# A change to a kernel

A Trainium2 kernel in raw Bass. Each change is traced through the code before it is run; then its result is given, and at the end why.

## The inputs

The reference program's inputs, by name, type and shape:

~~~text
x: float32 [1250, 768]
src: int32 [41250]
dst: int32 [41250]
L0_gnn_W_fc: float32 [64, 64]
L0_gnn_attn_l: float32 [12, 64]
L0_gnn_attn_r: float32 [12, 64]
L0_gnn_W_res: float32 [64, 64]
L0_mix_w_qkv: float32 [768, 2304]
L0_mix_w_proj: float32 [768, 768]
L0_mix_b_proj: float32 [768]
L0_ffn_Wg: float32 [3, 768]
L0_ffn_W1: float32 [3, 768, 384]
L0_ffn_b1: float32 [3, 384]
L0_ffn_W2: float32 [3, 384, 768]
L0_ffn_b2: float32 [3, 768]
L1_gnn_W: float32 [768, 768]
L1_gnn_b: float32 [768]
L1_mix_W_qkv: float32 [768, 2304]
L1_mix_b_qkv: float32 [2304]
L1_mix_W_proj: float32 [768, 768]
L1_mix_b_proj: float32 [768]
L1_ffn_ln1_g: float32 [768]
L1_ffn_ln1_b: float32 [768]
L1_ffn_qkv_w: float32 [768, 2304]
L1_ffn_qkv_b: float32 [2304]
L1_ffn_proj_w: float32 [768, 768]
L1_ffn_proj_b: float32 [768]
L1_ffn_ln2_g: float32 [768]
L1_ffn_ln2_b: float32 [768]
L1_ffn_gate_w: float32 [768, 8]
L1_ffn_w1: float32 [8, 768, 384]
L1_ffn_b1: float32 [8, 384]
L1_ffn_w2: float32 [8, 384, 768]
L1_ffn_b2: float32 [8, 768]
~~~

## The kernel

This version passes the check below. Parts that the changes do not touch are left out, as marked.

~~~python
from contextlib import ExitStack
import concourse.bass as bass
# ... lines 3 to 8 stand in the diff
ACT = mybir.ActivationFunctionType
AX_X = mybir.AxisListType.X
P = 128
N = 1250
D = 768
KT = D // P
TT = 125
NT = N // TT
H = 12
E = 41250
EG = 3
ES = E // (TT * EG)
CHUNKS = ((0, 418), (418, 416), (834, 416))
# ... lines 22 to 26 left out
def wide(ap, n):
    return ap.unsqueeze(1).broadcast_to([ap.shape[0], n, ap.shape[1]])
def stage_constants(nc, g):
    g.new_stage()
    with nc.Block() as block:
        filled = g.sem("const_filled")
        done = g.sem("const_done")
        @block.gpsimd
        def _(pool):
            pool.memset(g.ident[:, :], 0.0).then_inc(filled, 1)
            pool.memset(g.ones[:, :], 1.0).then_inc(filled, 1)
            pool.memset(g.pair_mask[:, :], 0.0).then_inc(filled, 1)
            pool.memset(g.eps5[:, :], LN_EPS).then_inc(filled, 1)
            pool.wait_ge(filled, 4)
            pool.affine_select(out=g.ident[:, :], in_=g.ident[:, :], compare_op=ALU.not_equal, fill=1.0,
                               base=0, pattern=[[-1, P]], channel_multiplier=1).then_inc(done, 1)
        @block.vector
        def _(dve):
            dve.wait_ge(filled, 4)
            dve.memset(g.pair_mask[0:64, 0:64], 1.0).then_inc(done, 1)
            dve.memset(g.pair_mask[64:128, 64:128], 1.0).then_inc(done, 1)
def stage_adjacency(nc, g, src, dst):
    g.new_stage()
    with ExitStack() as c:
# ... lines 51 to 63 left out
        before = g.sb(c, "before", [NT, NT], F32)
# ... lines 65 to 74 left out
        made = g.sem("adj_ids_made")
        floats = g.sem("adj_floats")
        turned = g.sem("adj_turned")
        vec = g.sem("adj_vec")
        cnt = g.sem("adj_cumulative")
        ranged = g.sem("adj_ranges_stored")
        hots = g.sem("adj_onehots")
        used = g.sem("adj_onehots_used")
        counted = g.sem("adj_counted")
        staged_s = g.sem("adj_staged")
        turned_t = g.sem("adj_counts_turned")
# ... lines 86 to 91 stand in the diff
            def _(sp):
                for n, e in ((0, src), (1, dst)):
                    sp.dma_start(edge_rows[:, n], e.rearrange("(r g e) -> r g e", g=EG, e=TT)).then_inc(loaded, 16)
                sp.wait_ge(vec, 12)
                sp.dma_start(loop_row[0:1, :], loop_i[:, :]).then_inc(ranged, 16)
            @block.gpsimd
            def _(pool):
                pool.iota(node_ids[:, :], pattern=[[1, N]], base=0, channel_multiplier=0).then_inc(made, 1)
                pool.iota(tile_ids[:, 0], pattern=[[1, ES]], base=1, channel_multiplier=0).then_inc(made, 1)
                pool.iota(tile_ids[:, 1], pattern=[[-1, ES]], base=ES, channel_multiplier=0).then_inc(made, 1)
                pool.iota(block_lo_i[:, 0:1], pattern=[[0, 1]], base=0, channel_multiplier=TT).then_inc(made, 1)
                pool.iota(block_lo_i[:, 1:2], pattern=[[0, 1]], base=TT, channel_multiplier=TT).then_inc(made, 1)
                pool.memset(before[:, :], 1.0).then_inc(made, 1)
                pool.memset(zeros[:, :], 0.0).then_inc(made, 1)
                pool.wait_ge(made, 7)
                pool.affine_select(out=before[:, :], in_=before[:, :], compare_op=ALU.is_gt, fill=0.0,
                                   base=0, pattern=[[1, NT]], channel_multiplier=-1).then_inc(made, 1)
# ... lines 109 to 114 stand in the diff
                    pool.wait_ge(mask_kept, b + 1)
            @block.vector
            def _(dve):
                dve.wait_ge(loaded, 32)
                dve.tensor_copy(edge_f[:, :, :, :], edge_rows[:, :, :, :]).then_inc(floats, 1)
                dve.wait_ge(floats, 1)
                dve.tensor_reduce(tile_range[:, 0:1], edge_f[:, 1].rearrange("r g e -> r (g e)"), AX_X, ALU.min).then_inc(floats, 1)
                dve.tensor_reduce(tile_range[:, 1:2], edge_f[:, 1].rearrange("r g e -> r (g e)"), AX_X, ALU.max).then_inc(floats, 1)
                dve.wait_ge(made, 8)
                dve.tensor_copy(node_ids16[:, :], node_ids[:, :]).then_inc(vec, 1)
                dve.tensor_copy(tile_idf[:, :, :], tile_ids[:, :, :]).then_inc(vec, 1)
                dve.tensor_copy(block_lo[:, :], block_lo_i[:, :]).then_inc(vec, 1)
                dve.wait_ge(turned, 1)
                dve.tensor_copy(edge_cols[:, 0], ps[0][0:TT, 0:ES * EG].rearrange("p (g r) -> p g r", g=EG)).then_inc(vec, 1)
                dve.tensor_copy(edge_cols[:, 1], ps[1][0:TT, 0:ES * EG].rearrange("p (g r) -> p g r", g=EG)).then_inc(vec, 1)
                dve.wait_ge(turned, 2)
# ... lines 131 to 135 left out
                dve.scalar_tensor_tensor(out=touches[:, :], in0=range_rows[:, 1], scalar=block_lo[:, 0:1],
                                         in1=touches[:, :], op0=ALU.is_ge, op1=ALU.mult).then_inc(vec, 1)
                dve.wait_ge(vec, 9)
                dve.tensor_tensor(range_rows[:, :, :], tile_idf[:, :, :], wide(touches[:, :], 2), ALU.mult).then_inc(vec, 1)
                dve.wait_ge(vec, 10)
                dve.tensor_reduce(first_last[:, 0:2], range_rows[:, :, :], AX_X, ALU.max).then_inc(vec, 1)
                dve.wait_ge(vec, 11)
                dve.tensor_scalar(first_last[:, 2:3], first_last[:, 1:2], -1.0, float(ES), ALU.mult, ALU.add).then_inc(cnt, 1)
# ... lines 144 to 146 left out
                dve.tensor_tensor(first_last[:, 4:5], first_last[:, 0:1], first_last[:, 3:4], ALU.subtract).then_inc(cnt, 1)
                dve.wait_ge(cnt, 3)
                dve.tensor_scalar(first_last[:, 5:6], first_last[:, 4:5], 1.0, None, ALU.max).then_inc(cnt, 1)
                dve.wait_ge(turned, 3)
                dve.tensor_copy(loop_f[:, 0:1], ps[4][0:NT, 0:1]).then_inc(cnt, 1)
                dve.wait_ge(cnt, 5)
                dve.tensor_tensor(loop_f[:, 1:2], loop_f[:, 0:1], first_last[:, 5:6], ALU.add).then_inc(cnt, 1)
                dve.tensor_tensor(loop_f[:, 2:3], first_last[:, 3:4], loop_f[:, 0:1], ALU.subtract).then_inc(cnt, 1)
# ... lines 155 to 157 left out
                dve.sem_inc(used, SLOTS)
                with dve.Fori(0, NT) as b:
                    lo = dve.value_load(loop_row[0:1, bass.ds(b * 3, 1)], min_val=0, max_val=ES * NT - 1)
                    hi = dve.value_load(loop_row[0:1, bass.ds(b * 3 + 1, 1)], min_val=1, max_val=ES * NT)
                    shift = dve.value_load(loop_row[0:1, bass.ds(b * 3 + 2, 1)], min_val=-ES * NT, max_val=ES)
                    with dve.Fori(lo, hi) as i:
                        t = nc.s_assert_within(dve.snap(i + shift), 0, ES - 1)
                        slot = dve.snap(i % SLOTS)
                        dve.wait_ge(used, i + 1)
                        for e in range(EG):
                            dve.tensor_scalar(hot_dst[:, bass.ds(slot, 1), e].squeeze(1), node_ids16[:, bass.ds(b * TT, TT)],
                                              edge_cols[:, 1, e, bass.ds(t, 1)], None, ALU.is_equal)
                            op = dve.tensor_scalar(hot_src[:, bass.ds(slot, 1), e].squeeze(1), node_ids16[:, :],
                                                   edge_cols[:, 0, e, bass.ds(t, 1)], None, ALU.is_equal)
                        op.then_inc(hots, 1)
            @block.scalar
            def _(act):
                act.sem_inc(kept, 1)
                with act.Fori(0, NT) as b:
                    act.wait_ge(counted, b + 1)
                    act.wait_ge(masked_s, b + 1)
                    for n, (c0, w) in enumerate(CHUNKS):
                        op = act.activation(staged[:, c0:c0 + w], ps[n][0:TT, 0:w], ACT.Copy)
                    op.then_inc(staged_s, 1)
                    act.wait_ge(turned_t, b + 1)
                    for j0, j1 in ((0, 4), (4, 8), (8, 10)):
                        op = act.activation(g.counts_T[:, j0:j1, bass.ds(b * TT, TT)],
                                            ps[4 + j0 // 4][0:TT, 0:(j1 - j0) * TT].rearrange("p (j d) -> p j d", j=j1 - j0), ACT.Copy)
                    op.then_inc(kept, 1)
            @block.tensor
            def _(pe):
                pe.wait_ge(floats, 1)
                for n in range(2):
                    for k in range(EG):
                        op = pe.transpose(ps[n][0:TT, k * ES:(k + 1) * ES], edge_f[:, n, k], g.ident[0:ES, 0:ES])
                op.then_inc(turned, 1)
                pe.wait_ge(floats, 3)
                for n in range(2):
                    op = pe.matmul(ps[2 + n][0:NT, 0:ES], tile_range[:, n:n + 1].broadcast_to([ES, NT]), g.ident[0:ES, 0:ES],
                                   start=True, stop=True)
                op.then_inc(turned, 1)
                pe.wait_ge(cnt, 4)
                pe.matmul(ps[4][0:NT, 0:1], before[:, :], first_last[:, 5:6], start=True, stop=True).then_inc(turned, 1)
                pe.wait_ge(vec, 12)
                pe.wait_ge(ranged, 16)
                with pe.Fori(0, NT) as b:
# ... lines 204 to 223 left out
                    pe.wait_ge(kept, b + 1)
# ... lines 225 to 228 left out
def stage_load(nc, g, x):
    g.new_stage()
    with ExitStack() as c:
        x_rows = g.sb(c, "x_rows", [TT, NT, D], F32)
        loaded = [g.sem(f"x_loaded{i}") for i in range(NT)]
        turned = g.sem("x_turned")
        kept = g.sem("x_kept")
        ps = g.psum
        with nc.Block() as block:
# ... lines 238 to 242 left out
            def _(pe):
                for t in range(NT):
                    pe.wait_ge(loaded[t], 16)
                    if t >= 4:
                        pe.wait_ge(kept, t - 3)
# ... lines 248 to 259 left out
def stage_store(nc, g, out, add=None):
    g.new_stage()
    with ExitStack() as c:
        rows = g.sb(c, "out_rows", [TT, 2, D], F32)
        turned = g.sem("out_turned")
        kept = g.sem("out_kept")
        whole = g.sem("out_whole")
        stored = [g.sem(f"out_stored{i}") for i in range(2)]
        ps = g.psum
# ... lines 269 to 299 left out
def stage_norm(nc, g, name, src, dst, gamma=None, beta=None):
    g.new_stage()
    with ExitStack() as c:
# ... lines 303 to 307 left out
        summed = g.sem(f"{name}_summed")
# ... lines 309 to 313 left out
        inverted = g.sem(f"{name}_inverted")
        scaled = g.sem(f"{name}_scaled")
        gb_loaded = g.sem(f"{name}_gb_loaded")
        ps = g.psum
        n_ch = len(CHUNKS)
        with nc.Block() as block:
# ... lines 320 to 337 left out
            def _(act):
# ... lines 339 to 350 left out
                def to_std(n):
# ... lines 352 to 355 left out
                    act.activation(std[:, n % 2, 0:w], ps[3 + n][:, 0:w], ACT.Sqrt, bias=g.eps5[:, 0:1],
                                   scale=1.0 / D).then_inc(rooted, 1)
# ... lines 358 to 385 left out
def stage_gat_project(nc, g, W):
    g.new_stage()
    with ExitStack() as c:
# ... lines 389 to 396 left out
        turned = g.sem("gatp_turned")
        kept = g.sem("gatp_kept")
        folded = g.sem("gatp_folded")
        rhs_ready = g.sem("gatp_rhs_ready")
        projected = g.sem("gatp_projected")
# ... lines 402 to 406 left out
        ps = g.psum
# ... lines 408 to 479 left out
def stage_gat_max(nc, g):
    g.new_stage()
    with ExitStack() as c:
# ... lines 483 to 490 left out
        maxed = g.sem("gatm_maxed")
        chain = g.sem("gatm_chain")
        turned = g.sem("gatm_turned")
        row_kept = g.sem("gatm_row_kept")
        stored = g.sem("gatm_stored")
        ps = g.psum
# ... lines 497 to 539 left out
def stage_gat_attend(nc, g):
    g.new_stage()
    with ExitStack() as c:
# ... lines 543 to 545 left out
        low = g.sb(c, "gat_low", [TT, 2, N], F32)
        high = g.sb(c, "gat_high", [TT, 2, N], F32)
        prob = g.sb(c, "gat_prob", [TT, 2, N], F32)
        den = g.sb(c, "gat_den", [P, N], F32)
        inv = g.sb(c, "gat_inv", [P, N], F32)
        agg = den
        ones_s = g.sem("gata_ones")
# ... lines 553 to 563 left out
        ps = g.psum
        n2 = 2 * NT
        with nc.Block() as block:
# ... lines 567 to 585 left out
            def _(act):
                with act.Fori(0, KT) as p:
                    def lower(i):
# ... lines 589 to 591 left out
                        act.activation(low[:, i % 2], v_wide[:, h], ACT.Identity,
                                       bias=g.a1_fifth[:, j, bass.ds(2 * p + h, 1)]).then_inc(low_s, 1)
                    def expo(i):
                        act.wait_ge(high_s, n2 * p + i + 3)
                        act.activation(high[:, i % 2], high[:, i % 2], ACT.Exp).then_inc(exp_s, 1)
# ... lines 597 to 608 left out
            def _(dve):
# ... lines 610 to 613 left out
                with dve.Fori(0, KT) as p:
# ... lines 615 to 623 left out
                    def weigh(i):
                        j = i % NT
                        dve.wait_ge(exp_s, n2 * p + i + 1)
                        dve.wait_ge(used, n2 * p + i + 1)
                        dve.scalar_tensor_tensor(out=prob[:, i % 2], in0=high[:, i % 2], scalar=1.0, in1=g.counts_T[:, j],
                                                 op0=ALU.min, op1=ALU.mult).then_inc(prob_s, 1)
# ... lines 630 to 669 left out
def project_T(pe, banks, w, src):
    for k in range(KT):
        for n, (c0, wd) in enumerate(CHUNKS):
            op = pe.matmul(banks[n][:, 0:wd], w[:, k], src[:, k, c0:c0 + wd], start=(k == 0), stop=(k == KT - 1))
    return op
def stage_mix0(nc, g, w_qkv, src, o_T):
    g.new_stage()
    with ExitStack() as c:
# ... lines 678 to 684 left out
        inv = g.sb(c, "mix0_inv", [P, N], F32)
        ones_s = g.sem("mix0_ones")
        loaded = g.sem("mix0_w_loaded")
        w_used = g.sem("mix0_w_used")
        projected = g.sem("mix0_projected")
        lows = g.sem("mix0_lows")
# ... lines 691 to 696 left out
        done = g.sem("mix0_done")
        ps = g.psum
# ... lines 699 to 772 left out
def stage_linear(nc, g, name, w, bias, src, kt, mt, func, dst=None, add_to=None, scale=1.0, times=None, expert=None):
    g.new_stage()
    with ExitStack() as c:
# ... lines 776 to 780 left out
        bias_loaded = g.sem(f"{name}_bias_loaded")
        bias_s = g.sem(f"{name}_bias_scaled")
        summed = g.sem(f"{name}_summed")
        taken = g.sem(f"{name}_taken")
        added = g.sem(f"{name}_added")
        ps = g.psum
# ... lines 787 to 837 left out
def stage_choose(nc, g, w_gate, src, weight, expert):
    g.new_stage()
    NE = 3
    with ExitStack() as c:
# ... lines 842 to 851 left out
        ps = g.psum
        top, exps, total, inv, prob, is1, is2, nof = (slice(0, 1), slice(1, 4), slice(4, 5), slice(5, 6),
# ... lines 854 to 891 left out
def stage_gcn(nc, g, w_gcn, bias, src, x_T):
    g.new_stage()
    HALF = D // 2
    with ExitStack() as c:
# ... lines 896 to 909 left out
        projected = g.sem("gcn_projected")
        h_s = g.sem("gcn_h_s")
        summed = g.sem("gcn_summed")
        scaled = g.sem("gcn_scaled")
        added = g.sem("gcn_added")
        ps = g.psum
        with nc.Block() as block:
# ... lines 917 to 951 left out
            def _(act):
# ... lines 953 to 956 left out
                for i in range(2 * NT):
                    t, half = i % NT, i // NT
                    act.wait_ge(projected, i + 1)
                    act.activation(h[:, t, half * HALF:(half + 1) * HALF], ps[4 + i % 4][0:TT, 0:HALF], ACT.Copy,
                                   scale=norm_cols[:, t:t + 1]).then_inc(h_s, 1)
            @block.vector
            def _(dve):
                for j in range(NT):
                    own = g.counts_T[:, j, j * TT:(j + 1) * TT]
# ... lines 966 to 983 left out
def stage_mix1(nc, g, w_qkv, b_qkv, src, o_T):
    g.new_stage()
    EPS = 1e-6
    with ExitStack() as c:
# ... lines 988 to 1011 left out
        bias_loaded = g.sem("mix1_bias_loaded")
# ... lines 1013 to 1015 left out
        w_used = g.sem("mix1_w_used")
        projected = g.sem("mix1_projected")
# ... lines 1018 to 1020 left out
        ps = g.psum
        STEPS = 44
        at = {}
        with nc.Block() as block:
            @block.vector
            def _(dve):
                dve.sem_inc(dve_s, 1)
                with dve.Fori(0, KT) as p:
# ... lines 1029 to 1107 left out
                    assert n[0] == STEPS, n[0]
            @block.sync
            def _(sp):
                sp.dma_start(bias_q[:, :], b_qkv[0:D].rearrange("(m f) -> f m", f=P), allow_slow_non_contiguous=True).then_inc(bias_loaded, 16)
                with sp.Fori(0, KT) as p:
                    sp.wait_ge(w_used, p + 1)
                    for n in range(3):
                        sp.dma_start(w[:, :, n], w_qkv.rearrange("(k f) (n m) -> f k n m", f=P, n=3)[:, :, n, bass.ds(p * P, P)]).then_inc(loaded, 16)
                    sp.wait_ge(kv_bias_free, p + 1)
                    for n in range(2):
                        sp.dma_start(bias_kv[:, n], b_qkv.rearrange("(n m) -> n m", n=3)[n + 1:n + 2, bass.ds(p * P, P)].partition_broadcast(TT)).then_inc(kv_bias_loaded, 16)
            @block.gpsimd
            def _(pool):
                pool.memset(eps[:, :], EPS).then_inc(eps_s, 1)
                pool.sem_inc(w_used, 1)
                pool.sem_inc(kv_bias_free, 1)
                with pool.Fori(0, KT) as p:
                    pool.wait_ge(dve_s, STEPS * p + at["kv4"])
                    pool.sem_inc(kv_bias_free, 1)
            @block.tensor
            def _(pe):
                pe.wait_ge(eps_s, 1)
                with pe.Fori(0, KT) as p:
                    pe.wait_ge(loaded, 48 * p + 48)
                    pe.wait_ge(dve_s, STEPS * p + 1)
                    project_T(pe, ps[0:3], w[:, :, 0], src).then_inc(projected, 1)
                    for t in range(NT):
                        for kk in range(KT):
                            op = pe.matmul(ps[3 + t // 2][0:TT, (t % 2) * 256:(t % 2) * 256 + 256],
                                           src[:, kk, t * TT:(t + 1) * TT], w[:, kk, 1:3, :],
                                           start=(kk == 0), stop=(kk == KT - 1))
                        if t % 2:
                            op.then_inc(projected, 1)
                    pe.wait_ge(projected, 6 * p + 6)
                    pe.sem_inc(w_used, 1)
                    def made(name):
                        pe.wait_ge(dve_s, STEPS * p + at[name])
# ... lines 1145 to 1151 left out
                    pe.matmul(ps[4][0:TT, 0:P], col_wide[:, 0], g.ident[:, :], start=True, stop=True).then_inc(pe_s, 1)
# ... lines 1153 to 1158 left out
                    pe.matmul(ps[4][0:TT, 0:P], col_wide[:, 1], g.ident[:, :], start=True, stop=True).then_inc(pe_s, 1)
# ... lines 1160 to 1172 left out
            def _(act):
                act.wait_ge(bias_loaded, 16)
                act.wait_ge(eps_s, 1)
                with act.Fori(0, KT) as p:
                    act.wait_ge(projected, 6 * p + 1)
                    for i, (c0, wd) in enumerate(CHUNKS):
                        act.activation(q[:, c0:c0 + wd], ps[i][:, 0:wd], ACT.Sigmoid, bias=bias_q[:, bass.ds(p, 1)],
                                       accum_out=q_sums[:, i:i + 1]).then_inc(act_s, 1)
                    for b in range(5):
                        act.wait_ge(dve_s, STEPS * p + at[f"kv{b}"])
                        act.activation(k[:, 2 * b:2 * b + 2], k[:, 2 * b:2 * b + 2], ACT.Sigmoid).then_inc(act_s, 1)
                    act.wait_ge(dve_s, STEPS * p + at["comp2"])
                    act.activation(outgoing[:, 3], comp[:, 2], ACT.Exp).then_inc(act_s, 1)
                    act.wait_ge(pe_s, 12 * p + 8)
                    for i, (c0, wd) in enumerate(CHUNKS):
                        op = act.activation(alloc[:, c0:c0 + wd], ps[5 + i][:, 0:wd], ACT.Sigmoid, bias=eps[:, 0:1])
# ... lines 1189 to 1231 stand in the diff
                sp.dma_start(bias_qk[:, :, :], b_qkv[0:2 * D].rearrange("(n m f) -> f n m", f=P, n=2), allow_slow_non_contiguous=True).then_inc(bias_loaded, 16)
                with sp.Fori(0, KT) as p:
# ... lines 1234 to 1369 stand in the diff
    with ExitStack() as c:
        wg = g.sb(c, "gates_w", [P, KT, NE], F32)
        b2_sb = g.sb(c, "gates_b2", [NE, D], F32)
        logit = g.sb(c, "gates_logit", [TT, NT, NE], F32)
        above = g.sb(c, "gates_above", [TT, NT, NE, NE], F32)
        equal = g.sb(c, "gates_equal", [TT, NT, NE, NE], F32)
        lower = g.sb(c, "gates_lower", [TT, NE, NE], F32)
        rank = g.sb(c, "gates_rank", [TT, NT, NE], F32)
        top = g.sb(c, "gates_top", [TT, NT, 3], F32)
        diff = g.sb(c, "gates_diff", [TT, NT, NE], F32)
# ... lines 1380 to 1386 left out
        exped = g.sem("gates_exped")
        gated = g.sem("gates_gated")
        turned = g.sem("gates_turned")
# ... lines 1390 to 1393 left out
        ps = g.psum
        with nc.Block() as block:
# ... lines 1396 to 1403 left out
            def _(pool):
                pool.memset(lower[:, :, :], 1.0).then_inc(lower_s, 1)
                pool.wait_ge(lower_s, 1)
                pool.affine_select(out=lower[:, :, :], in_=lower[:, :, :], compare_op=ALU.is_gt, fill=0.0,
                                   base=0, pattern=[[1, NE], [-1, NE]], channel_multiplier=0).then_inc(lower_s, 1)
            @block.tensor
            def _(pe):
                pe.wait_ge(loaded, 32)
                for t in range(NT):
                    for k in range(KT):
                        op = pe.matmul(ps[0][0:TT, t * NE:(t + 1) * NE], src[:, k, t * TT:(t + 1) * TT], wg[:, k],
# ... lines 1415 to 1417 left out
                for t in range(NT):
                    if t >= 2:
                        pe.wait_ge(row_kept, t - 1)
                    pe.transpose(ps[t % 2][0:NE, 0:TT], gate[:, t], g.ident[0:TT, 0:TT]).then_inc(turned, 1)
# ... lines 1422 to 1429 left out
            def _(act):
                act.wait_ge(diffed, 1)
                act.activation(diff[:, :, :], diff[:, :, :], ACT.Exp).then_inc(exped, 1)
            @block.vector
            def _(dve):
# ... lines 1435 to 1441 left out
                step(dve.tensor_reduce(top[:, :, 0:1], logit[:, :, :], AX_X, ALU.max))
                dve.tensor_tensor(diff[:, :, :], logit[:, :, :], top[:, :, 0:1].broadcast_to([TT, NT, NE]), ALU.subtract).then_inc(diffed, 1)
# ... lines 1444 to 1448 left out
                step(dve.tensor_tensor(equal[:, :, :, :], equal[:, :, :, :], lower[:, :, :].unsqueeze(1).broadcast_to([TT, NT, NE, NE]), ALU.mult))
                step(dve.tensor_tensor(above[:, :, :, :], above[:, :, :, :], equal[:, :, :, :], ALU.add))
                step(dve.tensor_reduce(rank[:, :, :], above[:, :, :, :], AX_X, ALU.add))
                dve.wait_ge(exped, 1)
# ... lines 1453 to 1455 left out
                dve.tensor_tensor(gate[:, :, :], diff[:, :, :], top[:, :, 2:3].broadcast_to([TT, NT, NE]), ALU.mult).then_inc(gated, 1)
                for t in range(NT):
                    dve.wait_ge(turned, t + 1)
# ... lines 1459 to 1464 left out
def stage_experts(nc, g, w1, b1, w2, src, z_T):
    g.new_stage()
    NE, HT = 8, 3
    with ExitStack() as c:
# ... lines 1469 to 1483 left out
        ps = g.psum
        w1_v = w1.rearrange("e (k f) m -> f e k m", f=P)
        w2_v = w2.rearrange("e (k f) m -> f e k m", f=P)
        with nc.Block() as block:
            @block.sync
            def _(sp):
# ... lines 1490 to 1493 left out
                with sp.Fori(1, NE) as e:
                    sp.wait_ge(up, HT * e)
                    sp.dma_start(w1_sb[:, :, :], w1_v[:, bass.ds(e, 1)].squeeze(1)).then_inc(w1_loaded, 16)
                    sp.wait_ge(gated, HT * e)
                    sp.dma_start(gate[:, :], g.gates_dram[bass.ds(e, 1), :].partition_broadcast(P)).then_inc(gate_loaded, 16)
                    sp.wait_ge(down, KT * e + 1)
                    sp.dma_start(w2_sb[:, :, :], w2_v[:, bass.ds(e, 1)].squeeze(1)).then_inc(w2_loaded, 16)
# ... lines 1501 to 1532 left out
            def _(act):
                act.wait_ge(b1_loaded, 16)
                with act.Fori(0, NE) as e:
                    for m in range(HT):
                        act.wait_ge(up, HT * e + m + 1)
                        for n, (c0, wd) in enumerate(CHUNKS):
                            op = act.activation(hid[:, m, c0:c0 + wd], ps[3 * (m % 2) + n][:, 0:wd], ACT.Gelu,
                                                bias=b1_sb[:, bass.ds(e, 1), m:m + 1].squeeze(1))
# ... lines 1541 to 1562 left out
        self.ident = self.sb(ctx, "ident", [P, P], F32)
# ... lines 1564 to 1567 left out
    def sb(self, ctx, name, shape, dt):
        return ctx.enter_context(self.nc.sbuf_tensor(name, shape, dt))
    def sem(self, name):
        s = self.nc.alloc_semaphore(name)
        self.stage_sems.append(s)
        return s
# ... lines 1574 to 1580 left out
def program(nc, x, src, dst, W, out, until=None):
    with ExitStack() as ctx:
# ... lines 1583 to 1608 left out
        with ExitStack() as c:
            o_T = g.sb(c, "o_T", [P, KT, N], F32)
# ... lines 1611 to 1630 left out
        with ExitStack() as c:
            o_T = g.sb(c, "o_T1", [P, KT, N], F32)
# ... lines 1633 to 1639 left out
        with ExitStack() as c:
            o_T = g.sb(c, "o_T2", [P, KT, N], F32)
# ... lines 1642 to 1647 left out
        stage_store(nc, g, out, add=g.z_T)
# ... lines 1649 to 1664 left out
~~~

## The check

Each version is built for the chip and then run in the instruction-level simulator with its race detector on. The run must end, and the outputs must be finite and agree with the reference within bounds. A version can fail by a data race, a semaphore race, a deadlock, NaN or inf, wrong values, a read of memory that it has not written, or a refusal by the build. The simulator fills memory that was never written with NaN and refuses most reads of bytes that still belong to an earlier tile. The race detector takes semaphore waits and drains, with what follows from them, as order. Queue order serves between TensorE's matmuls and transposes, except in the row-tile case below; on another engine it does not order a compute instruction's write after an earlier compute instruction's read, whatever the distance. It also counts as data races, when nothing orders them, two engines on one PSUM bank and 32-partition quadrant, reads included; two matmuls from different row tiles of one tiling mode into one bank and quadrant; and two Pool instructions in which different Q7 cores both read or both write the same 16 partitions, the cores being counted from each operand's start partition. A wait on an engine's compute instruction covers its earlier compute instructions. Most reads of SBUF or PSUM bytes last written under another tensor's name are refused, padding included.

## Change 1, to the kernel above

~~~diff
--- before.py
+++ after.py
@@ -3,6 +3,7 @@
 from concourse import mybir
 F32 = mybir.dt.float32
 F16 = mybir.dt.float16
+F32R = mybir.dt.float32r
 BF16 = mybir.dt.bfloat16
 I32 = mybir.dt.int32
 ALU = mybir.AluOpType
@@ -86,6 +87,7 @@
         kept = g.sem("adj_kept")
         masked_s = g.sem("adj_masked")
         mask_kept = g.sem("adj_mask_kept")
+        mask_turn = g.sem("adj_mask_turn")
         ps = g.psum
         with nc.Block() as block:
             @block.sync
@@ -109,6 +111,7 @@
                 pool.sem_inc(masked_s, 1)
                 with pool.Fori(0, NT) as b:
                     pool.wait_ge(staged_s, b + 1)
+                    pool.sem_inc(mask_turn, 1)
                     pool.tensor_scalar(no_edge_row, staged[:, :], 0.5, -BIG, ALU.is_lt, ALU.mult).then_inc(masked_s, 1)
                     pool.wait_ge(masked_s, b + 2)
                     pool.tensor_copy(g.no_edge[:, bass.ds(b, 1)].squeeze(1), no_edge_row).then_inc(mask_kept, 1)
@@ -1189,43 +1192,52 @@
                     op.then_inc(act_s, 1)
 def stage_attention(nc, g, w_qkv, b_qkv, src, o_T):
     g.new_stage()
-    G = 2
-    GW = G * TT
     STEPS = 2 * NT
-    GROUPS = STEPS // G
+    NC = len(CHUNKS)
+    CH = STEPS * NC
+    MC = NT * NC
     with ExitStack() as c:
         w = g.sb(c, "att_w", [P, KT, 3, P], F32)
         bias_qk = g.sb(c, "att_bias_qk", [P, 2, KT], F32)
-        bias_q8 = g.sb(c, "att_bias_q8", [P, KT], F32)
         bias_v = g.sb(c, "att_bias_v", [TT, 2, 64], F32)
-        q = g.sb(c, "att_q", [P, N], F32)
-        k = g.sb(c, "att_k", [P, N], F32)
+        q_a = g.sb(c, "att_q_a", [P, 2, N], F32R)
+        q_b = g.sb(c, "att_q_b", [P, 2, N], F32R)
+        k_a = g.sb(c, "att_k_a", [P, 2, N], F32R)
+        k_b = g.sb(c, "att_k_b", [P, 2, N], F32R)
         v = g.sb(c, "att_v", [TT, NT, 3, 64], F32)
-        top = g.sb(c, "att_top", [TT, 2, 3], F32)
-        neg_top = g.sb(c, "att_neg_top", [TT, 2], F32)
+        block_mask = g.sb(c, "att_block_mask", [NT, NT, TT], BF16)
+        top = g.sb(c, "att_top", [TT, NT, NC], F32)
+        neg_top = g.sb(c, "att_neg_top", [TT, NT], F32)
         prob = g.sb(c, "att_prob", [TT, 2, N], F32)
-        prob_T = g.sb(c, "att_prob_T", [TT, 2, NT, GW], F32)
-        inv = g.sb(c, "att_inv", [P, 2, GW], F32)
-        ones_s = g.sem("att_ones")
+        raw = g.sb(c, "att_raw", [P, 2, N], F32)
+        inv = g.sb(c, "att_inv", [P, N], F32)
+        filled = g.sem("att_filled")
         bias_loaded = g.sem("att_bias_loaded")
-        bias_s = g.sem("att_bias_scaled")
         loaded = g.sem("att_w_loaded")
         v_bias_loaded = g.sem("att_v_bias_loaded")
         w_used = g.sem("att_w_used")
         projected = g.sem("att_projected")
+        highs = g.sem("att_highs")
+        copied = g.sem("att_q_b_copied")
+        copy_turn = g.sem("att_copy_turn")
+        lows = g.sem("att_lows")
         v_s = g.sem("att_v_s")
-        qk_s = g.sem("att_qk_s")
+        sampled = g.sem("att_sampled")
+        reduced = g.sem("att_reduced")
+        maxed = g.sem("att_maxed")
+        turned = g.sem("att_max_turned")
+        shifts = g.sem("att_shifts")
         scored = g.sem("att_scored")
-        tops = g.sem("att_tops")
-        maxed = g.sem("att_maxed")
         exped = g.sem("att_exped")
-        turned = g.sem("att_turned")
-        kept = g.sem("att_kept")
         summed = g.sem("att_summed")
+        taken = g.sem("att_taken")
         inverted = g.sem("att_inverted")
         done = g.sem("att_done")
         ps = g.psum
         THIRDS = ((0, 4), (4, 8), (8, 10))
+        own = (slice(0, 64), slice(64, 128))
+        other = (slice(64, 128), slice(0, 64))
+        shift_rows = (slice(64, 64 + NT), slice(0, NT))
         with nc.Block() as block:
             @block.sync
             def _(sp):
@@ -1234,136 +1246,191 @@
                     sp.wait_ge(w_used, p + 1)
                     for n in range(3):
                         sp.dma_start(w[:, :, n], w_qkv.rearrange("(k f) (n m) -> f k n m", f=P, n=3)[:, :, n, bass.ds(p * P, P)]).then_inc(loaded, 16)
-                    sp.wait_ge(done, GROUPS * p + 1)
+                    sp.wait_ge(v_s, 3 * p + 1)
                     sp.dma_start(bias_v[:, :, :].rearrange("p h e -> p (h e)"),
                                  b_qkv.rearrange("(n m) -> n m", n=3)[2:3, bass.ds(p * P, P)].partition_broadcast(TT)).then_inc(v_bias_loaded, 16)
             @block.gpsimd
             def _(pool):
-                pool.memset(v[:, :, 1], 1.0).then_inc(ones_s, 1)
                 pool.sem_inc(w_used, 1)
-                pool.sem_inc(done, 1)
+                fills = [(v[:, :, 1], 1.0), (block_mask[:, :, :], 0.0)]
+                for h in range(2):
+                    fills += [(q_b[other[h], h].bitcast(F32), 0.0), (k_b[other[h], h].bitcast(F32), 0.0),
+                              (k_b[shift_rows[h], h].bitcast(F32), 1.0)]
+                for n, (to, value) in enumerate(fills):
+                    pool.memset(to, value).then_inc(filled, 1)
+                    pool.wait_ge(filled, n + 1)
+                pool.affine_select(out=block_mask[:, :, :], in_=block_mask[:, :, :], compare_op=ALU.not_equal, fill=1.0,
+                                   base=0, pattern=[[-1, NT], [0, TT]], channel_multiplier=1).then_inc(filled, 1)
+                pool.wait_ge(filled, 9)
+                with pool.Fori(0, KT) as p:
+                    pool.wait_ge(highs, 2 * p + 1)
+                    pool.sem_inc(copy_turn, 1)
+                    for h in range(2):
+                        pool.tensor_copy(q_b[own[h], h], q_a[own[h], h]).then_inc(copied, 1)
+                    pool.wait_ge(copied, 2 * p + 2)
             @block.tensor
             def _(pe):
-                pe.wait_ge(ones_s, 1)
+                pe.wait_ge(filled, 9)
                 with pe.Fori(0, KT) as p:
                     pe.wait_ge(loaded, 48 * p + 48)
-                    pe.wait_ge(done, GROUPS * p + 1)
-                    for b, (t0, t1) in enumerate(THIRDS):
-                        for t in range(t0, t1):
-                            for kk in range(KT):
-                                op = pe.matmul(ps[b][0:TT, (t - t0) * P:(t - t0 + 1) * P], src[:, kk, t * TT:(t + 1) * TT],
-                                               w[:, kk, 2], start=(kk == 0), stop=(kk == KT - 1))
-                        op.then_inc(projected, 1)
+                    pe.wait_ge(exped, CH * p + NC)
                     project_T(pe, ps[3:6], w[:, :, 0], src).then_inc(projected, 1)
-                    pe.wait_ge(v_s, 3 * p + 1)
-                    project_T(pe, (ps[6], ps[7], ps[0]), w[:, :, 1], src).then_inc(projected, 1)
-                    pe.wait_ge(projected, 5 * p + 5)
-                    pe.sem_inc(w_used, 1)
+                    pe.wait_ge(taken, 2 * p + 1)
+                    project_T(pe, ps[0:3], w[:, :, 1], src).then_inc(projected, 1)
+                    pe.wait_ge(lows, 3 * p + 1)
+                    def project_v(t):
+                        b = t // 4
+                        for kk in range(KT):
+                            op = pe.matmul(ps[3 + b][0:TT, (t % 4) * P:(t % 4 + 1) * P], src[:, kk, t * TT:(t + 1) * TT],
+                                           w[:, kk, 2], start=(kk == 0), stop=(kk == KT - 1))
+                        if t + 1 == THIRDS[b][1]:
+                            op.then_inc(projected, 1)
+                    def sample(s):
+                        h, t, n = s // MC, s % MC // NC, s % NC
+                        c0, wd = CHUNKS[n]
+                        if s == 0:
+                            pe.wait_ge(lows, 3 * p + 2)
+                        if s == MC:
+                            pe.wait_ge(shifts, 2 * p + 1)
+                        pe.wait_ge(reduced, CH * p + s + 1)
+                        pe.matmul(ps[6 + s % 2][0:TT, 0:wd], q_a[:, h, t * TT:(t + 1) * TT], k_a[:, h, c0:c0 + wd],
+                                  start=True, stop=True).then_inc(sampled, 1)
+                    def turn_maxima(h):
+                        pe.wait_ge(maxed, 2 * p + h + 1)
+                        pe.matmul(ps[6][0:NT, 0:TT], neg_top[:, :], g.ident[0:TT, 0:TT], start=True, stop=True).then_inc(turned, 1)
                     def scores(i):
-                        h, t = i // NT, i % NT
-                        if i:
-                            pe.wait_ge(exped, STEPS * p + i)
-                        else:
-                            pe.wait_ge(qk_s, 2 * p + 2)
-                            pe.wait_ge(v_s, 3 * p + 3)
+                        h, j = i // NT, i % NT
+                        if i == 0:
+                            pe.wait_ge(lows, 3 * p + 3)
+                            pe.wait_ge(copied, 2 * p + 2)
+                            pe.wait_ge(v_s, 3 * p + 4)
+                        if j == 0:
+                            pe.wait_ge(shifts, 2 * p + h + 1)
                         for n, (c0, wd) in enumerate(CHUNKS):
-                            op = pe.matmul(ps[n][0:TT, 0:wd], q[64 * h:64 * h + 64, t * TT:(t + 1) * TT],
-                                           k[64 * h:64 * h + 64, c0:c0 + wd], start=True, stop=True)
-                        op.then_inc(scored, 1)
-                    def turn(i):
-                        pe.wait_ge(exped, STEPS * p + i + 1)
-                        if i:
-                            pe.wait_ge(kept, STEPS * p + i)
-                        for b, (j0, j1) in enumerate(THIRDS):
-                            for j in range(j0, j1):
-                                op = pe.transpose(ps[3 + b][0:TT, (j - j0) * TT:(j - j0 + 1) * TT], prob[:, i % 2, j * TT:(j + 1) * TT],
-                                                  g.ident[0:TT, 0:TT])
-                        op.then_inc(turned, 1)
-                    def weigh(gr, half):
-                        h = gr * G // NT
-                        if half == 0:
-                            pe.wait_ge(kept, STEPS * p + G * gr + G)
-                            if gr >= 2:
-                                pe.wait_ge(done, GROUPS * p + gr)
-                        for j in range(5 * half, 5 * half + 5):
-                            op = pe.matmul(ps[6 + gr % 2][:, 0:GW], v[:, j, h:h + 2], prob_T[:, gr % 2, j],
-                                           start=(j == 0), stop=(j == NT - 1))
-                        if half:
+                            pe.wait_ge(exped, CH * p + NC * i + n + 1)
+                            pe.matmul(ps[3 + n][0:TT, 0:wd], k_a[:, h, j * TT:(j + 1) * TT], q_a[:, h, c0:c0 + wd], start=True, stop=False)
+                            pe.matmul(ps[3 + n][0:TT, 0:wd], k_b[:, h, j * TT:(j + 1) * TT], q_b[:, h, c0:c0 + wd],
+                                      start=False, stop=True).then_inc(scored, 1)
+                    def weigh(i, n):
+                        h, j = i // NT, i % NT
+                        c0, wd = CHUNKS[n]
+                        if n == 0:
+                            pe.wait_ge(exped, CH * p + NC * i + 2 * NC)
+                            if j == 0:
+                                pe.wait_ge(taken, 2 * p + h + 1)
+                        op = pe.matmul(ps[n][:, 0:wd], v[:, j, h:h + 2], prob[:, i % 2, c0:c0 + wd], start=(j == 0), stop=(j == NT - 1))
+                        if n == NC - 1:
                             op.then_inc(summed, 1)
+                    AHEAD = 4
+                    for t in range(AHEAD):
+                        project_v(t)
+                    for t in range(NT):
+                        for n in range(NC):
+                            sample(t * NC + n)
+                        if t + AHEAD < NT:
+                            project_v(t + AHEAD)
+                        if t + AHEAD == NT:
+                            pe.wait_ge(projected, 5 * p + 5)
+                            pe.sem_inc(w_used, 1)
+                    turn_maxima(0)
+                    s = MC
+                    scores(0)
                     for i in range(STEPS):
-                        scores(i)
-                        if i >= 1:
-                            turn(i - 1)
-                        if i >= 3:
-                            weigh((i - 3) // 2, (i - 3) % 2)
-                    turn(STEPS - 1)
-                    for i in range(STEPS, STEPS + 3):
-                        weigh((i - 3) // 2, (i - 3) % 2)
+                        if i + 1 < STEPS:
+                            scores(i + 1)
+                        for n in range(NC):
+                            for _ in range(2 if n == 1 else 1):
+                                if s < CH:
+                                    sample(s)
+                                    s += 1
+                            weigh(i, n)
+                        if i == NT - 3:
+                            turn_maxima(1)
             @block.scalar
             def _(act):
+                act.sem_inc(exped, NC)
+                act.sem_inc(taken, 1)
                 act.wait_ge(bias_loaded, 16)
-                act.activation(bias_q8[:, :], bias_qk[:, 0], ACT.Copy, scale=0.125).then_inc(bias_s, 1)
-                act.wait_ge(bias_s, 1)
                 with act.Fori(0, KT) as p:
-                    act.wait_ge(projected, 5 * p + 4)
-                    for n, (c0, wd) in enumerate(CHUNKS):
-                        op = act.activation(q[:, c0:c0 + wd], ps[3 + n][:, 0:wd], ACT.Identity, bias=bias_q8[:, bass.ds(p, 1)], scale=0.125)
-                    op.then_inc(qk_s, 1)
-                    act.wait_ge(projected, 5 * p + 5)
-                    for bk, (c0, wd) in zip((6, 7, 0), CHUNKS):
-                        op = act.activation(k[:, c0:c0 + wd], ps[bk][:, 0:wd], ACT.Identity, bias=bias_qk[:, 1, bass.ds(p, 1)])
-                    op.then_inc(qk_s, 1)
-                    def expo(i):
-                        act.wait_ge(maxed, STEPS * p + i + 1)
-                        if i >= 2:
-                            act.wait_ge(turned, STEPS * p + i - 1)
+                    for i, (to, b0) in enumerate(((q_a, 3), (k_a, 0))):
+                        act.wait_ge(projected, 5 * p + i + 1)
                         for n, (c0, wd) in enumerate(CHUNKS):
-                            op = act.activation(prob[:, i % 2, c0:c0 + wd], ps[n][0:TT, 0:wd], ACT.Exp, bias=neg_top[:, i % 2:i % 2 + 1])
-                        op.then_inc(exped, 1)
-                    def keep(i):
-                        gr = i // G
-                        act.wait_ge(turned, STEPS * p + i + 1)
-                        if gr >= 2 and i % G == 0:
-                            act.wait_ge(summed, GROUPS * p + gr - 1)
-                        for b, (j0, j1) in enumerate(THIRDS):
-                            op = act.activation(prob_T[:, gr % 2, j0:j1, (i % G) * TT:(i % G + 1) * TT],
-                                                ps[3 + b][0:TT, 0:(j1 - j0) * TT].rearrange("p (j n) -> p j n", j=j1 - j0), ACT.Copy)
-                        op.then_inc(kept, 1)
+                            for h in range(2):
+                                op = act.activation(to[own[h], h, c0:c0 + wd], ps[b0 + n][own[h], 0:wd], ACT.Identity,
+                                                    bias=bias_qk[own[h], i, bass.ds(p, 1)])
+                        op.then_inc(highs, 1)
+                    def take(h):
+                        act.wait_ge(summed, STEPS * p + NT * (h + 1) + 2)
+                        act.wait_ge(done, 2 * p + h + 1)
+                        for n, (c0, wd) in enumerate(CHUNKS):
+                            op = act.activation(raw[:, h, c0:c0 + wd], ps[n][:, 0:wd], ACT.Copy)
+                        op.then_inc(taken, 1)
                     for i in range(STEPS):
-                        if i >= 1:
-                            keep(i - 1) if i >= 2 else None
-                        expo(i)
-                        if i == 1:
-                            keep(0)
-                    keep(STEPS - 1)
+                        act.wait_ge(summed, STEPS * p + i + 1)
+                        for n, (c0, wd) in enumerate(CHUNKS):
+                            act.wait_ge(scored, CH * p + NC * i + n + 1)
+                            act.activation(prob[:, i % 2, c0:c0 + wd], ps[3 + n][0:TT, 0:wd], ACT.Exp, scale=0.125).then_inc(exped, 1)
+                        if i == NT:
+                            take(0)
+                    take(1)
             @block.vector
             def _(dve):
+                dve.sem_inc(reduced, 2)
+                dve.sem_inc(summed, 2)
+                dve.sem_inc(v_s, 1)
+                dve.sem_inc(done, 2)
+                dve.wait_ge(bias_loaded, 16)
+                dve.wait_ge(filled, 9)
                 with dve.Fori(0, KT) as p:
+                    def low(i, to, high, b0, half):
+                        for n, (c0, wd) in enumerate(CHUNKS):
+                            for h in range(2):
+                                op = dve.scalar_tensor_tensor(out=to[half[h], h, c0:c0 + wd], in0=ps[b0 + n][own[h], 0:wd],
+                                                              scalar=bias_qk[own[h], i, bass.ds(p, 1)],
+                                                              in1=high[own[h], h, c0:c0 + wd].bitcast(F32),
+                                                              op0=ALU.add, op1=ALU.subtract)
+                        op.then_inc(lows, 1)
+                    dve.wait_ge(highs, 2 * p + 1)
+                    low(0, q_a, q_a, 3, other)
+                    dve.wait_ge(highs, 2 * p + 2)
+                    for h in range(2):
+                        op = dve.tensor_copy(k_a[other[h], h], k_a[own[h], h])
+                    op.then_inc(lows, 1)
+                    low(1, k_b, k_a, 0, own)
                     dve.wait_ge(v_bias_loaded, 16 * p + 16)
-                    for b, (t0, t1) in enumerate(THIRDS):
-                        dve.wait_ge(projected, 5 * p + b + 1)
-                        dve.tensor_tensor(v[:, t0:t1, 0:3:2], ps[b][0:TT, 0:(t1 - t0) * P].rearrange("p (t h e) -> p t h e", h=2, e=64),
+                    def keep_v(b):
+                        t0, t1 = THIRDS[b]
+                        dve.wait_ge(projected, 5 * p + b + 3)
+                        dve.tensor_tensor(v[:, t0:t1, 0:3:2], ps[3 + b][0:TT, 0:(t1 - t0) * P].rearrange("p (t h e) -> p t h e", h=2, e=64),
                                           bias_v[:, :, :].unsqueeze(1).broadcast_to([TT, t1 - t0, 2, 64]), ALU.add).then_inc(v_s, 1)
-                    def most(i):
-                        dve.wait_ge(scored, STEPS * p + i + 1)
-                        for n, (c0, wd) in enumerate(CHUNKS):
-                            dve.tensor_reduce(top[:, i % 2, n:n + 1], ps[n][0:TT, 0:wd], AX_X, ALU.max).then_inc(tops, 1)
-                        dve.wait_ge(tops, 3 * (STEPS * p + i + 1))
-                        dve.tensor_reduce(neg_top[:, i % 2:i % 2 + 1], top[:, i % 2], AX_X, ALU.max, negate=True).then_inc(maxed, 1)
-                    def finish(gr):
-                        h, t0 = gr * G // NT, (gr * G % NT) * TT
-                        mine, other = slice(64 * h, 64 * h + 64), slice(64 - 64 * h, 128 - 64 * h)
-                        dve.wait_ge(summed, GROUPS * p + gr + 1)
-                        dve.reciprocal(inv[mine, gr % 2], ps[6 + gr % 2][other, 0:GW]).then_inc(inverted, 1)
-                        dve.wait_ge(inverted, GROUPS * p + gr + 1)
-                        dve.tensor_tensor(o_T[mine, bass.ds(p, 1), t0:t0 + GW].squeeze(1), ps[6 + gr % 2][mine, 0:GW], inv[mine, gr % 2],
-                                          ALU.mult).then_inc(done, 1)
-                    for i in range(STEPS):
-                        most(i)
-                        if i >= 5 and i % 2:
-                            finish((i - 5) // 2)
-                    finish(GROUPS - 2)
-                    finish(GROUPS - 1)
+                    def most(s):
+                        wd = CHUNKS[s % NC][1]
+                        dve.wait_ge(sampled, CH * p + s + 1)
+                        dve.tensor_reduce(top[:, s % MC // NC, s % NC:s % NC + 1], ps[6 + s % 2][0:TT, 0:wd], AX_X, ALU.max).then_inc(reduced, 1)
+                    def shift(h):
+                        dve.wait_ge(reduced, CH * p + MC * (h + 1) + 2)
+                        dve.tensor_reduce(neg_top[:, :], top[:, :, :], AX_X, ALU.max, negate=True).then_inc(maxed, 1)
+                        dve.wait_ge(turned, 2 * p + h + 1)
+                        dve.tensor_tensor(q_b[shift_rows[h], h].rearrange("p (t n) -> p t n", n=TT), wide(ps[6][0:NT, 0:TT], NT),
+                                          block_mask[:, :, :], ALU.mult).then_inc(shifts, 1)
+                    def finish(h):
+                        dve.wait_ge(taken, 2 * p + h + 2)
+                        dve.reciprocal(inv[own[h], :], raw[other[h], h]).then_inc(inverted, 1)
+                        dve.wait_ge(inverted, 2 * p + h + 1)
+                        dve.tensor_tensor(o_T[own[h], bass.ds(p, 1), :].squeeze(1), raw[own[h], h], inv[own[h], :], ALU.mult).then_inc(done, 1)
+                    keep_v(0)
+                    for s in range(MC):
+                        most(s)
+                        if s == 4 * NC:
+                            keep_v(1)
+                        if s == 7 * NC:
+                            keep_v(2)
+                    shift(0)
+                    for s in range(MC, CH):
+                        most(s)
+                    shift(1)
+                    finish(0)
+                    finish(1)
 def stage_gates(nc, g, gate_w, b2, src, z_T):
     g.new_stage()
     NE = 8
~~~

### Trace

**Step 1. Hunks in order.**
- Header: `F32R` is added.
- `stage_adjacency`: the semaphore `mask_turn` is added, with a Pool `sem_inc` after the `staged_s` wait.
- `stage_attention` declarations: q, k, `prob_T` and the scaled bias go. `q_a`, `q_b`, `k_a`, `k_b` [P,2,N] F32R, `block_mask`, a wider `top` and `neg_top`, `raw` and a full `inv` come, with new semaphores.
- SP: the bias_v load waits on `v_s` instead of `done`.
- Pool: eight fills, one `affine_select`, and two copies of `q_a` into `q_b` per pair.
- PE: q and v use banks 3-5, k and output use 0-2, samples and turned maxima use 6-7. Scores are computed key-major, so the probability transposes disappear.
- ACT: high parts, Exp per chunk, `take`.
- DVE: low parts, v, maxima, shift, finish.

**Step 2. `mask_turn`.** No printed line waits on it. It sits between a wait and the tensor_scalar and touches no data. The old `masked_s` and `mask_kept` counts stay the same.

**Step 3. Fills.** Is each byte of the 128-row F32R operands written before PE reads it? For h=0, own is 0:64 and other is 64:128. `q_a[own]` comes from ACT and `q_a[other]` from `low(0)`. `k_a[own]` comes from ACT and `k_a[other]` from the DVE copy. `q_b[own]` comes from Pool, while `q_b[other]` is memset and rows 64:74 are then written by `shift`. `k_b[own]` comes from `low(1)`, and `k_b[other]` is 0 with rows 64:74 at 1. For h=1 the shift rows are 0:10, inside other = 0:64. The fills number 2+6=8 and the select makes 9, which matches `wait_ge(filled, 9)` on PE and DVE. Each fill is followed by its own wait, so overlapping memsets on different Q7 core assignments are ordered. The two loop copies cover 0:64 and 64:128, which are disjoint, and `wait_ge(copied, 2 * p + 2)` closes each trip.

**Step 4. Arithmetic.** The first score matmul gives k_hi·q_hi + k_hi·q_lo and the second gives k_lo·q_hi plus the shift. `block_mask` is 1 where p−t=0, so row r of `q_b` holds `neg_top` of query tile r only. Against ones, the sum is minus that query's maximum. The rounding of the shift is the same for every key and cancels in the quotient. Exp has scale 0.125 over unscaled scores, and the bias is likewise unscaled. The maximum omits only the k_lo term, so overflow is not in sight. `v[:, j, 0:2]` is [v0, ones], which gives values in rows 0:64 and the sum in 64:128. For h=1, `v[:, j, 1:3]` reverses this. `finish` takes `raw[other]` for the reciprocal, which is correct for both.

**Step 5. Projections, p=0 and p=1.** PE waits exped ≥ 3, which the initial 3 meets. At p=1 the value 63 means all 60 Exps are done, so banks 3-5 are free. k waits taken ≥ 1, then ≥ 3, so both `take`s have left banks 0-2. v overwrites banks 3-5 after lows ≥ 3p+1, and `low(0)` itself waited for ACT's highs. Projected counts are q 1, k 2, v 3, 4, 5, and `keep_v(b)` waits b+3. v fills 4·128=512 columns, exactly one bank. Its groups in a bank run one after another, so a `start` clears only finished groups.

**Step 6. Samples.** Reduced starts at 2. s=0 needs 1, s=2 needs 3, meaning `most(0)` is done with bank 6. s=29 needs 30. `turn_maxima(0)` waits maxed, after all thirty reductions. s=30 waits shifts ≥ 1 before reusing bank 6. From i=0, four samples go out per step, so the second thirty end during i=7. `turn_maxima(1)` follows at i=NT−3=7, just in time. `shift(1)` waits 60+2=62, equal to the initial 2 plus 60. Next p, s=0 needs 61, which was reached at `most(58)`, and PE waited shifts 2p+2 in `scores(10)` before that.

Could DVE stall on v? `most(12)` precedes `keep_v(1)`, while `project_v(7)` is issued at t=3 before sample 12. `project_v(9)` is at t=5, before sample 21. Neither blocks.

**Step 7. Main loop.** `scores(0)` waits lows 3, copied 2, v_s 4 (1+3) and shifts 1. `weigh(0)` waits exped 6 = 3+3. `scores(11)` needs exped up to 36 = 3+33, given by Exp step 10, which ACT issues before `take(0)`. `take(0)` waits summed 12 = 2+10, so `weigh(9)` is done, and done ≥ 1. `weigh(10)` waits taken 2. Since `scores(10)` was issued before `weigh(9)`, no cycle arises. At the last step `take(1)` waits 22 = 2+20. For prob slots, Exp i=2 needs summed 3, i.e. `weigh(0)`. At p=1, i=0 needs 21, i.e. `weigh(18)`, the last user of slot 0.

**Step 8. Same-engine rewrites on DVE.** Queue order does not save a write after a read here. `most(30)` rewrites `top` read by `shift(0)`, and the `turned` wait follows PE's wait on `maxed`, which closes it. `neg_top` is rewritten after `turned` as well. `inv[own]` at p+1 follows `taken`, whose `take` waited for the earlier `done`. The Trainium skill's VectorE page says a same-engine read after write needs a semaphore, and `wait_ge(inverted, ...)` stands between reciprocal and multiply.

**Step 9. Cross-engine rewrites.** ACT rewrites `q_a` at p+1 after projected, which PE issues after every earlier sample and score. Pool's read of `q_a` is covered because PE waited for `copied`. Pool's rewrite of `q_b` follows highs, hence the same chain. SP's bias_v load at p=1 needs v_s 4, all three `keep_v`s. DVE's initial `summed` increment is the only one that can meet the first wait, since PE's depend on ACT's Exp.

**Step 10. Operand legality.** Pool touches SBUF only. `low` has one PSUM tensor and one SBUF tensor, with the pointer scalar at the same start partition as that tensor. `finish` has both SBUF inputs on `own[h]`. Outputs per matmul are at most 418 columns. Both operands of each F32R matmul share that dtype, and the chunk widths are even. Memsets go through `bitcast(F32)`. Whether the builder objects to F32R bytes made by a F32 memset, the Trainium skill does not say.

**Step 11. Space.** The stage grows from about 59.5 kB to about 85 kB per partition. The resident tensors are largely left out, so the total cannot be formed.

**Step 12. Weighing.** No count, bank or byte is found open. The riskiest new access is bank 6 shared by samples and turned maxima, closed by `pe.wait_ge(shifts, 2 * p + 1)` at s == MC. What remains is a build refusal over F32R or over space, neither shown by a printed line. The forecast is a pass.

Verdict before the run: it passes the check (chance of passing: 77 in 100).

### Result

The version passed the check.

## Why change 1 passed

A near version failed with a data race:

~~~text
RaceCondition: Serialization hazard (Pool instruction with Q7 core 4 writing SBUF partitions 64-79 then Pool instruction with Q7 core 0 writing SBUF partitions 64-79): the earlier instruction is Pool instruction #57 and engine Pool is only synchronized with Pool instructions through #56 when the current instruction issues; two Q7 cores both reading, or both writing, the same 16 SBUF partitions at the same time can corrupt data and hang the Pool engine (seen on trn2 hardware). Make the Pool engine wait for the earlier instruction's completion before it issues the current one.
Earlier instruction:
[cut]
~~~

From that version to this one:

~~~diff
--- before.py
+++ after.py
@@ -1220,4 +1220,5 @@
         highs = g.sem("att_highs")
         copied = g.sem("att_q_b_copied")
+        copy_turn = g.sem("att_copy_turn")
         lows = g.sem("att_lows")
         v_s = g.sem("att_v_s")
@@ -1252,18 +1253,20 @@
             def _(pool):
                 pool.sem_inc(w_used, 1)
-                pool.memset(v[:, :, 1], 1.0).then_inc(filled, 1)
-                pool.memset(block_mask[:, :, :], 0.0).then_inc(filled, 1)
+                fills = [(v[:, :, 1], 1.0), (block_mask[:, :, :], 0.0)]
                 for h in range(2):
-                    pool.memset(q_b[other[h], h].bitcast(F32), 0.0).then_inc(filled, 1)
-                    pool.memset(k_b[other[h], h].bitcast(F32), 0.0).then_inc(filled, 1)
-                pool.wait_ge(filled, 6)
+                    fills += [(q_b[other[h], h].bitcast(F32), 0.0), (k_b[other[h], h].bitcast(F32), 0.0),
+                              (k_b[shift_rows[h], h].bitcast(F32), 1.0)]
+                for n, (to, value) in enumerate(fills):
+                    pool.memset(to, value).then_inc(filled, 1)
+                    pool.wait_ge(filled, n + 1)
                 pool.affine_select(out=block_mask[:, :, :], in_=block_mask[:, :, :], compare_op=ALU.not_equal, fill=1.0,
                                    base=0, pattern=[[-1, NT], [0, TT]], channel_multiplier=1).then_inc(filled, 1)
-                for h in range(2):
-                    pool.memset(k_b[shift_rows[h], h].bitcast(F32), 1.0).then_inc(filled, 1)
+                pool.wait_ge(filled, 9)
                 with pool.Fori(0, KT) as p:
+                    pool.wait_ge(highs, 2 * p + 1)
+                    pool.sem_inc(copy_turn, 1)
                     for h in range(2):
-                        pool.wait_ge(highs, 2 * p + 1)
                         pool.tensor_copy(q_b[own[h], h], q_a[own[h], h]).then_inc(copied, 1)
+                    pool.wait_ge(copied, 2 * p + 2)
             @block.tensor
             def _(pe):
~~~

The fragile place is the run of Pool memsets at the head of `stage_attention`. `v[:, :, 1]` starts at partition 0 and spans 125 partitions, so its core 4 writes 64-79. `q_b[other[0], 0]` and `k_b[other[0], 0]` start at partition 64. Cores are counted from the operand's start (a settled rule for Pool compute instructions), so core 0 writes 64-79 there.

The bytes differ, but the message's rule concerns two Q7 cores both reading, or both writing, the same 16 partitions at once, and here waiting for the earlier instruction's completion separates them. The Trainium skill's GPSIMD page agrees that consecutive Pool instructions are no barrier between cores.

The near version issued six memsets and only then `pool.wait_ge(filled, 6)`. Its message names core 4 then core 0 on 64-79, with Pool synchronized only through #56 when #57 matters. The pair is likely the `v` memset and the `q_b` memset at 64; the cut message does not print them. `block_mask` spans only 10 partitions and has no core 4 share.

Here `pool.wait_ge(filled, n + 1)` follows every memset, so none overlaps the next. `pool.wait_ge(filled, 9)` closes the select. The two loop copies use cores 0-3 on 0-63 and cores 0-3 on 64-127, which are disjoint, and `pool.wait_ge(copied, 2 * p + 2)` closes each trip.

On a chip. No chip run of this version is shown, and a pass in the simulator leaves that open.

The trace in hindsight. The forecast was right. Step 3 decided it: "Each fill is followed by its own wait, so overlapping memsets on different Q7 core assignments are ordered", with the two copies found disjoint. It did not spell out core 4 against core 0 on 64-79. Step 12 ranked bank 6 as the riskiest access, though the near version broke at the fills. Recounted and agreeing: 8 fills plus the select make 9, exped 63 and 36, reduced 61, summed 12, 21 and 22, and 59512 and 85116 bytes. Step 11 could not form the total because resident tensors are left out, and step 10 left open F32 memsets into F32R bytes; the pass settles both for the check.

To carry over. When Pool fills or copies with different start partitions are added or reordered, count each one's Q7 cores from each operand's own start partition, and require a completion wait or an explicit drain between two in which different cores both read or both write the same 16 partitions, even when the tensors differ.
